# A change to a kernel

A Trainium2 kernel in Tile. Each change is traced through the code before it is run; then its result is given, and at the end why.

## The inputs

From the reference program:

~~~python
kernel_name = 'mk_recurrent_d2_jaxref_r8_4f5700'
~~~

The reference program's inputs, by name, type and shape:

~~~text
L0_attn_x: float32 [16, 256, 128]
L0_attn_Wq: float32 [128, 512]
L0_attn_Wk: float32 [128, 512]
L0_attn_Wv: float32 [128, 128]
L0_attn_Wg: float32 [128, 128]
L0_attn_Wgk1: float32 [128, 16]
L0_attn_Wgk2: float32 [16, 512]
L0_attn_bgk2: float32 [512]
L0_attn_Wo: float32 [128, 128]
L0_attn_gnw: float32 [32]
L0_ffn_Wg: float32 [8, 128]
L0_ffn_W1: float32 [8, 512, 128]
L0_ffn_b1: float32 [8, 512]
L0_ffn_Wo: float32 [128, 256]
L0_ffn_bo: float32 [128]
L1_attn_w_qkv: float32 [128, 384]
L1_attn_w_proj: float32 [128, 128]
L1_ffn_router_w: float32 [16, 128]
L1_ffn_router_bias: float32 [16]
L1_ffn_bank_mag: float32 [16, 128, 256]
L1_ffn_bank_freq: float32 [16, 128, 256]
L1_ffn_bank_phase: float32 [16, 256]
L1_ffn_bank_down: float32 [16, 256, 128]
L1_ffn_norm_w: float32 [128]
~~~

## The kernel

This version passes the check below. Parts that the changes do not touch are left out, as marked.

~~~python
import itertools
import math
from contextlib import ExitStack
import concourse.bass as bass
import concourse.tile as tile
from concourse import mybir
from concourse._compat import with_exitstack
from concourse.masks import make_causal_mask, make_identity, make_upper_triangular
F32 = mybir.dt.float32
I32 = mybir.dt.int32
BF16 = mybir.dt.bfloat16
AF = mybir.ActivationFunctionType
ALU = mybir.AluOpType
AX = mybir.AxisListType
PSUM = bass.MemoryType.PSUM
P = 128
D = 128
SEQ = 256
CH = 64
BT = 512
NTL = BT // P
NSQ = BT // SEQ
GH, DK, DV = 4, 128, 32
LOW = 16
E0, H0 = 8, 256
AH, AD = 16, 8
E1, H1 = 16, 256
CPB = 8
CP0 = 4
NCH1 = E1 * H1 // P
NT32 = 4096 // P
SLT0 = (2 * 4096 + E0 * (P - 1)) // P
SLT = (2 * 4096 + E1 * (P - 1)) // P
DX = D + 2
WROW = 2 * H1 + 2 * D + 2
FILL = 3
RATE = 0.93
NEG = -3.0e38
INV2PI = 1.0 / (2.0 * math.pi)
TWOPI = 6.283185
MAGIC = 12582912.0
LN_EXP = "natural_log_exp_and_others"
TRIG = "silu_and_others"
def bc(ap, shape):
    return ap.to_broadcast(shape)
def ib(ap, n):
    s = list(ap.shape)
    return ap.unsqueeze(len(s)).to_broadcast(s + [n])
# ... lines 49 to 56 left out
):
    nc = tc.nc
    NT = x.shape[0]
    NB = NT // BT
    cst = ctx.enter_context(tc.tile_pool(name="cst", bufs=1, side="left"))
    xv = x.rearrange("(b t p) d -> b p t d", p=P, t=NTL)
    ov = out.rearrange("(b t p) d -> b p t d", p=P, t=NTL)
    xs = [cst.tile([P, NTL, D], F32, tag=f"x{b}", name=f"x{b}") for b in range(NB)]
    xnx = [cst.tile([P, NTL, DX], F32, tag=f"xnx{b}", name=f"xnx{b}") for b in range(NB)]
    xns = [t[:, :, 0:D] for t in xnx]
    xnTs = [cst.tile([P, BT], F32, tag=f"xnT{b}", name=f"xnT{b}") for b in range(NB)]
    s_sbs = [t.rearrange("p (t d) -> p t d", t=NTL) for t in xnTs]
    nc.sync.dma_start(xs[0], xv[0])
    c0 = ctx.enter_context(ExitStack())
    w0p = c0.enter_context(tc.tile_pool(name="wl0", bufs=1, side="right"))
    sb_wq = w0p.tile([P, GH * DK], F32, name="sb_wq")
    sb_wk = w0p.tile([P, GH * DK], F32, name="sb_wk")
    sb_wvg = w0p.tile([P, 2 * D], F32, name="sb_wvg")
    sb_wgk1 = w0p.tile([P, GH * 32], F32, name="sb_wgk1")
    sb_wgk2 = w0p.tile([P, DK], F32, name="sb_wgk2")
    sb_wo = w0p.tile([P, D], F32, name="sb_wo")
    sb_gnw = w0p.tile([P, 1], F32, name="sb_gnw")
    sb_wg0 = w0p.tile([P, E0], F32, name="sb_wg0")
    sb_b1 = w0p.tile([P, E0, 4], F32, name="sb_b1")
    sb_wo0 = w0p.tile([P, H0 // P, D], F32, name="sb_wo0")
    sb_bo = w0p.tile([P, D], F32, name="sb_bo")
# ... lines 83 to 100 left out
    ident = cst.tile([P, P], F32, name="ident")
    make_identity(nc, ident)
    upper = cst.tile([P, P], F32, name="upper")
    make_upper_triangular(nc, upper, val=1.0, diag=True)
    causal = cst.tile([P, P], F32, name="causal")
    make_causal_mask(nc, causal, mask_val=NEG)
    rev = cst.tile([P, 16], F32, name="rev")
    nc.gpsimd.iota(rev, pattern=[[-1, 16]], base=16, channel_multiplier=0, allow_small_or_imprecise_dtypes=True)
    enum = cst.tile([P, 16], F32, name="enum")
    nc.gpsimd.iota(enum, pattern=[[1, 16]], base=0, channel_multiplier=0, allow_small_or_imprecise_dtypes=True)
    hmask = cst.tile([P, 4], F32, name="hmask")
# ... lines 112 to 114 left out
    one16 = cst.tile([P, 1], F32, name="one16")
    nc.vector.tensor_reduce(one16, ident.rearrange("p (s r) -> p r s", s=4)[:, LOW : LOW + 1, :], AX.X, ALU.add)
    eps5 = cst.tile([P, 1], F32, name="eps5")
    nc.gpsimd.memset(eps5, 1e-5)
    eps6 = cst.tile([P, 1], F32, name="eps6")
    nc.gpsimd.memset(eps6, 1e-6)
    rmask = w0p.tile([P, 2 * BT], F32, name="rmask")
    nc.gpsimd.memset(rmask, 1.0)
    nc.gpsimd.memset(rmask[:, 0 : 2 * BT : CH], 0.0)
    blk = w0p.tile([P, P], F32, name="blk")
# ... lines 125 to 127 left out
    ups = cst.tile([P, P], F32, name="ups")
    make_upper_triangular(nc, ups, val=1.0, diag=False)
    ones = cst.tile([P, P], F32, name="ones")
    nc.gpsimd.memset(ones, 1.0)
    tileno = cst.tile([P, 2 * NT32], F32, name="tileno")
    nc.gpsimd.iota(tileno, pattern=[[1, 2 * NT32]], base=0, channel_multiplier=0, allow_small_or_imprecise_dtypes=True)
    place = cst.tile([P, 1], F32, name="place")
    nc.gpsimd.iota(place, pattern=[[0, 1]], base=0, channel_multiplier=1, allow_small_or_imprecise_dtypes=True)
    places = cst.tile([P, P], F32, name="places")
    nc.gpsimd.iota(places, pattern=[[1, P]], base=0, channel_multiplier=0, allow_small_or_imprecise_dtypes=True)
    iot = cst.tile([P, SLT], F32, name="iot")
    nc.gpsimd.iota(iot, pattern=[[1, SLT]], base=0, channel_multiplier=0, allow_small_or_imprecise_dtypes=True)
    slotno = cst.tile([P, SLT], F32, name="slotno")
# ... lines 141 to 143 left out
    toks = [cst.tile([P, slt], I32, name=f"tok{lay}") for lay, slt in ((0, SLT0), (1, SLT))]
    rows = [cst.tile([P, slt], I32, name=f"row{lay}") for lay, slt in ((0, SLT0), (1, SLT))]
    seconds = [cst.tile([P, slt], F32, name=f"second{lay}") for lay, slt in ((0, SLT0), (1, SLT))]
    dram = ctx.enter_context(tc.tile_pool(name="dram", bufs=1, space=bass.MemoryType.DRAM))
    xnds, yds = [], []
    for lay, slt in ((0, SLT0), (1, SLT)):
        xnds.append(dram.tile([4096, DX], F32, name=f"xnd{lay}"))
        yds.append(dram.tile([2 * 4096 + slt * P, D], F32, name=f"yd{lay}"))
    SYNC = mybir.DependencyInfo(mybir.DependencyClass.Sync, mybir.DependencyReason.DATA)
    NOSYNC = mybir.DependencyInfo(mybir.DependencyClass.NoSync, mybir.DependencyReason.DATA)
    bank = dram.tile([E1, P, WROW], F32, name="bank")
    def bank_copies():
        yield nc.sync.dma_start(bank[:, :, 0:H1], freq)
        yield nc.sync.dma_start(bank[:, :, H1 : 2 * H1], mag)
        for c in range(H1 // P):
            cs = slice(2 * H1 + c * D, 2 * H1 + (c + 1) * D)
            yield nc.sync.dma_start(bank[:, :, cs], down[:, c * P : (c + 1) * P, :])
    sb_ph = cst.tile([P, NCH1], F32, name="sb_ph")
# ... lines 162 to 164 left out
    b1n = dram.tile([P, E0, 4], F32, name="b1n")
    nc.vector.tensor_scalar(sb_b1[:, :, 2:4], sb_b1[:, :, 2:4], -1.0, None, ALU.mult)
    nc.sync.dma_start(b1n, sb_b1)
    def staged(gens, ready=lambda b: True):
        gens, live, b = list(gens), [], 0
        while gens or live:
            if gens and ready(b):
                live.append(gens.pop(0))
                b += 1
            live = [g for g in live if next(g, g) is not g]
            yield
    def normed_T(pool, ps, b, on_act=False):
        xb, xn = xs[b], xns[b]
        mv = pool.tile([P, NTL, 2], F32, tag="mv", name="mv", bufs=3)
        for t in range(NTL):
            st = pool.tile([P, 6], F32, tag="st", name="st", bufs=2)
            nc.vector.bn_stats(st, xb[:, t, :])
            nc.vector.bn_aggr(mv[:, t, :], st)
        rs = pool.tile([P, NTL], F32, tag="rs", name="rs", bufs=3)
        nc.scalar.activation(rs, mv[:, :, 1], AF.Ln, bias=eps5)
        nc.scalar.activation(rs, rs, AF.Exp, scale=-0.5)
        if on_act:
            nb = pool.tile([P, NTL], F32, tag="nb", name="nb", bufs=3)
            nc.vector.scalar_tensor_tensor(nb, mv[:, :, 0], -1.0, rs, ALU.mult, ALU.mult)
        yield
        pt = ps[0].tile([P, NTL, P], F32, tag=ps[1], name="ptn")
# ... lines 191 to 202 left out
    def starts(pool, ne):
        rm = pool.tile([P, ne * NT32], F32, tag="rt_rm", name="rm")
        nc.gpsimd.memset(rm, 1.0)
        nc.gpsimd.memset(rm[:, 0 : ne * NT32 : NT32], 0.0)
        return rm
    def top_one(pool, s, ne, oh, m):
        nc.vector.tensor_reduce(m, s, AX.X, ALU.max)
        cand = pool.tile([P, NT32, ne], F32, tag="rt_c", name="rt_c")
        nc.vector.tensor_tensor(cand, s, ib(m, ne), ALU.is_equal)
        nc.vector.tensor_tensor(
            cand, cand, bc(rev[:, 16 - ne : 16].unsqueeze(1), [P, NT32, ne]), ALU.mult
        )
        cm = pool.tile([P, NT32], F32, tag="rt_m", name="rt_m")
        nc.vector.tensor_reduce(cm, cand, AX.X, ALU.max)
        nc.vector.tensor_tensor(oh, cand, ib(cm, ne), ALU.is_equal)
    def route(pool, ps, sc, ne, slt, lay, emap, rm, ptag, tkw):
        w_ = pool.tile([P, 2, NT32], F32, tag="rt_w", name="rt_w")
        w1_, w2_ = w_[:, 0, :], w_[:, 1, :]
        tv1 = pool.tile([P, NT32], F32, tag="rt_t1", name="rt_t1")
        tv2 = pool.tile([P, NT32], F32, tag="rt_t2", name="rt_t2")
        ohs = [pool.tile([P, NT32, ne], F32, tag=f"rt_oh{c}", name=f"rt_oh{c}") for c in range(2)]
# ... lines 224 to 253 left out
        msk = pool.tile([P, ne, NT32], F32, tag="rt_c", name="msk")
        nc.vector.tensor_tensor(msk.rearrange("p e n -> p n e"), ohs[0], ohs[1], ALU.add)
        cin = pool.tile([P, ne, NT32], F32, tag="rt_cin", name="cin")
# ... lines 257 to 260 left out
        pc = ps.tile([P, ne], F32, tag=ptag, name="pc")
        nc.tensor.matmul(pc, ones, cin[:, :, NT32 - 1], start=True, stop=True)
        cnt = pool.tile([P, ne], F32, tag="rt_cnt", name="rt_cnt")
        nc.vector.tensor_copy(cnt, pc)
        yield
        nt = pool.tile([P, ne], F32, tag="rt_nt", name="rt_nt")
        nc.vector.tensor_scalar(nt, cnt, 63.5, 1.0 / P, ALU.add, ALU.mult)
        nc.vector.tensor_scalar(nt, nt, MAGIC, MAGIC, ALU.add, ALU.subtract)
        inc = pool.tile([P, ne], F32, tag="rt_inc", name="rt_inc")
        nc.vector.tensor_tensor_scan(inc, ones[:, :ne], nt, 0.0, ALU.mult, ALU.add)
        base = pool.tile([P, ne], F32, tag="rt_base", name="rt_base")
# ... lines 272 to 274 left out
        rk = ps.tile([P, ne, NT32], F32, tag=ptag, name="rk")
# ... lines 276 to 278 left out
        slot = pool.tile([P, ne, NT32], F32, tag="rt_cin", name="slot")
        nc.vector.tensor_tensor(slot, rk, ib(base, NT32), ALU.add)
        ds = pool.tile([P, 2, NT32], F32, tag="rt_d", name="ds")
# ... lines 282 to 284 left out
        jt = pool.tile([P, 2, NT32], F32, tag="rt_j", name="jt")
# ... lines 286 to 289 left out
        ge = pool.tile([P, slt, ne], F32, tag="rt_ge", name="rt_ge")
        nc.vector.tensor_tensor(ge, bc(inc.unsqueeze(1), [P, slt, ne]), ib(iot[:, :slt], ne), ALU.is_le)
        em = pool.tile([P, slt], F32, tag="rt_em", name="rt_em")
        nc.vector.tensor_reduce(em, ge, AX.X, ALU.add)
        nc.vector.tensor_scalar(em, em, float(ne - 1), None, ALU.min)
        nc.vector.tensor_copy(emap, em[0:1, :])
        yield
        pT = ps.tile([P, 2, slt], F32, name="pT", **tkw)
        NH = NT32 // 4
        for c in range(2):
            for n0 in range(0, NT32, NH):
                ns = slice(n0, n0 + NH)
                ohp = pool.tile([P, NH, P], BF16, tag="rt_op", name="ohp", bufs=2)
                nc.vector.tensor_tensor(ohp, bc(places.unsqueeze(1), [P, NH, P]), ib(ds[:, c, ns], P), ALU.is_equal)
                ohj = pool.tile([P, NH, 2, slt], BF16, tag="rt_oj", name="ohj", bufs=2)
                hi, lo = ohj[:, :, 0, :], ohj[:, :, 1, :]
                nc.vector.tensor_tensor(hi, bc(iot[:, :slt].unsqueeze(1), [P, NH, slt]), ib(jt[:, c, ns], slt), ALU.is_equal)
                nc.scalar.activation(lo, hi, AF.Copy, scale=place)
                yield
                t0 = c * NT32 + n0
                nc.vector.tensor_tensor(hi, hi, ib(tileno[:, t0 : t0 + NH], slt), ALU.mult)
                for n in range(NH):
                    nc.tensor.matmul(
                        pT, ohp[:, n, :], ohj[:, n].rearrange("p a j -> p (a j)"), start=(t0 + n == 0),
                        stop=(t0 + n == 2 * NT32 - 1),
                    )
                yield
        tb = pool.tile([P, 2, slt], F32, tag="rt_tb", name="tb")
        nc.scalar.copy(tb, pT)
        row, tok = tb[:, 0, :], tb[:, 1, :]
        nc.vector.scalar_tensor_tensor(row, row, float(P), tok, ALU.mult, ALU.add)
        nc.vector.tensor_scalar(seconds[lay], row, 4096.0, None, ALU.is_ge)
        nc.vector.scalar_tensor_tensor(toks[lay], seconds[lay], -4096.0, row, ALU.mult, ALU.add)
        yield
        nc.vector.scalar_tensor_tensor(base, cnt, 2.0 * 4096 - 0.5, base, ALU.add, ALU.add)
        nc.vector.tensor_tensor(ge, ib(em, ne), bc(enum[:, :ne].unsqueeze(1), [P, slt, ne]), ALU.is_equal)
        nc.vector.tensor_tensor(ge, ge, bc(base.unsqueeze(1), [P, slt, ne]), ALU.mult)
        nc.vector.tensor_reduce(em, ge, AX.X, ALU.add)
        nc.vector.tensor_tensor(em, em, slotno[:, :slt], ALU.is_lt)
        nc.vector.tensor_tensor(em, em, slotno[:, :slt], ALU.mult)
        nc.vector.tensor_tensor(rows[lay], row, em, ALU.add)
        yield
    gives = ([], [])
    def slot_in(xg, lay, j, i):
        return nc.gpsimd.indirect_dma_start(
            out=xg[:, i, :], out_offset=None, in_=xnds[lay],
            in_offset=bass.IndirectOffsetOnAxis(ap=toks[lay][:, j : j + 1], axis=0),
        )
    def weigh(xg, lay, j0, n):
        return nc.vector.copy_predicated(
            xg[:, :n, D], seconds[lay][:, j0 : j0 + n].bitcast(I32), xg[:, :n, D + 1]
        )
    def slot_out(og, lay, j, i):
        give = nc.gpsimd.indirect_dma_start(
            out=yds[lay], out_offset=bass.IndirectOffsetOnAxis(ap=rows[lay][:, j : j + 1], axis=0),
            in_=og[:, i, :], in_offset=None,
        )
        tc.declare_no_dep(give.ins, group=f"gives{lay}", reason="results of different rows")
        tc.add_to_no_dep_group(f"gives{lay}", give.ins)
        gives[lay].append(give.ins)
        return give
    given, wanted, order, reached, turn = [], [], {}, [], [True]
    def passed(inst):
        reached[:] = [inst.ins.name]
    def behind(inst):
        for name in reached:
            tc.add_manual_dep(inst.ins, name, SYNC, reason="spread over other work")
    def pooled(inst, gives_=False):
        for other, name in order.items():
            if not (gives_ and other):
                tc.add_manual_dep(inst.ins, name, NOSYNC, reason="program order")
        order[gives_] = inst.ins.name
    def give(k):
        for args in given[:k]:
            inst = slot_out(*args)
            behind(inst)
            pooled(inst, True)
        del given[:k]
    def fetch(k):
        for args in wanted[:k]:
            inst = slot_in(*args)
            behind(inst)
            pooled(inst)
        del wanted[:k]
    def spread():
        turn[:] = [not turn[0]]
        if wanted and (turn[0] or not given):
            fetch(1)
        else:
            give(1)
    def results(pool, lay, b, tag="gg"):
        gg = pool.tile([P, 2, NTL, D], F32, tag=tag, name="gg")
        for c in range(2):
            r0 = c * 4096 + b * BT
            got = nc.sync.dma_start(gg[:, c], yds[lay][r0 : r0 + BT, :].rearrange("(t p) d -> p t d", p=P))
            for give in gives[lay]:
                tc.add_manual_dep(got.ins, give.name, SYNC, reason="results in rows")
        return gg
    def tile_expert(emap, j, ne):
        return nc.values_load(
            emap[0:1, j : j + 1], engines=[mybir.EngineType.SP], min_val=0, max_val=ne - 1,
            skip_runtime_bounds_check_because="clamped to the experts",
        )
    emap0 = cst.tile([1, SLT0], I32, name="emap0")
    emap1 = cst.tile([1, SLT], I32, name="emap1")
    w1p = ctx.enter_context(tc.tile_pool(name="wl1", bufs=1, side="left"))
    sb_wr = w1p.tile([P, E1], F32, name="sb_wr")
    sb_br = w1p.tile([P, E1], F32, name="sb_br")
    nc.sync.dma_start(sb_wr, wr)
    nc.gpsimd.dma_start(sb_br, br.partition_broadcast(P))
    sb_wqkv = w1p.tile([P, 3 * D], F32, name="sb_wqkv")
    sb_wproj = w1p.tile([P, D], F32, name="sb_wproj")
    sb_nw = w1p.tile([P, D], F32, name="sb_nw")
# ... lines 403 to 408 left out
    nc.gpsimd.dma_start(sb_nw, normw.partition_broadcast(P))
    c_ps = []
    ccmb = ctx.enter_context(ExitStack())
    ET = mybir.EngineType
    with ExitStack() as cg:
        big = cg.enter_context(tc.tile_pool(name="gbig", bufs=2, side="right"))
        wk_ = cg.enter_context(tc.tile_pool(name="gwk", bufs=2, side="right"))
        p2 = cg.enter_context(tc.tile_pool(name="gp2", bufs=1, space=PSUM))
        ps = cg.enter_context(tc.tile_pool(name="gps", bufs=2, space=PSUM))
        pa = cg.enter_context(tc.tile_pool(name="gpa", bufs=1, space=PSUM))
        a_bufs = []
        for i in range(2):
            a_sb = big.tile([P, GH, P], F32, tag=f"a{i}", name=f"a{i}", bufs=1)
# ... lines 422 to 424 left out
        def decays(b):
            xnT, s_sb = xnTs[b], s_sbs[b]
            p_low = ps.tile([P, BT], F32, tag="ps", name="p_low")
            nc.tensor.matmul(p_low, sb_wgk1, xnT, start=True, stop=True)
            lowT = wk_.tile([P, BT], F32, tag="lowT", name="lowT", bufs=1)
            nc.scalar.activation(lowT, p_low, AF.Identity, bias=one16)
            yield
            eg = big.tile([P, GH, BT], F32, tag="eg", name="eg", bufs=1)
            mid = wk_.tile([P, GH * NTL], F32, tag="mid", name="mid")
            zs, cums, eis = [], [], []
            def logs(u):
                pz = p2.tile([P, 2, BT], F32, tag="p2", name="pz")
                for c in range(2):
                    r = slice(32 * (2 * u + c), 32 * (2 * u + c) + 32)
                    nc.tensor.matmul(pz[:, c], sb_wgk2[r, :], lowT[r, :], start=True, stop=True)
                sp = wk_.tile([P, 2, BT], F32, tag="sp", name="sp")
                nc.scalar.activation(sp, pz, AF.Abs)
                nc.scalar.activation(sp, sp, AF.Exp, scale=-1.0)
                nc.scalar.activation(sp, sp, AF.Ln, bias=1.0)
                zs.append((pz, sp))
            def sums(u):
                pz, sp = zs[u]
                nc.vector.scalar_tensor_tensor(sp, pz, 0.0, sp, ALU.min, ALU.subtract)
                cum = wk_.tile([P, 2, BT], F32, tag="cum", name="cum")
# ... lines 449 to 458 left out
            def scales(u):
                nc.scalar.activation(eg[:, 2 * u : 2 * u + 2], cums[u], AF.Exp, scale=1.0 / 16.0)
                ei = wk_.tile([P, 2, BT], F32, tag="ei", name="ei")
                eis.append(ei)
                nc.scalar.activation(ei, cums[u], AF.Exp, scale=-1.0 / 16.0)
            qg = big.tile([P, GH, BT], F32, tag="qg", name="qg")
            kk = big.tile([P, GH, BT], F32, tag="kk", name="kk")
            def scaled(u, dst_, w_):
                hs = slice(2 * u, 2 * u + 2)
                pq = p2.tile([P, 2, BT], F32, tag="p2", name="pq")
                for c in range(2):
                    h = 2 * u + c
                    nc.tensor.matmul(pq[:, c], w_[:, h * DK : (h + 1) * DK], xnT, start=True, stop=True)
                if dst_ is qg:
                    passed(nc.vector.scalar_tensor_tensor(qg[:, hs], pq, DK**-0.5, eg[:, hs], ALU.mult, ALU.mult))
                else:
                    passed(nc.vector.tensor_tensor(kk[:, hs], pq, eis[u], ALU.mult))
# ... lines 476 to 493 left out
            v = wk_.tile([P, NTL, D], F32, tag="v", name="v")
            pv = ps.tile([P, NTL, D], F32, tag="ps", name="pv")
# ... lines 496 to 498 left out
            far = wk_.tile([P, GH, NSQ], F32, tag="far", name="far")
# ... lines 500 to 503 left out
            kg = big.tile([P, GH, NSQ, P], F32, tag="kg", name="kg", bufs=1)
# ... lines 505 to 508 left out
            pg = ps.tile([P, BT], F32, tag="ps", name="pg")
            nc.tensor.matmul(pg, sb_wvg[:, D : 2 * D], xnT, start=True, stop=True)
            sg = wk_.tile([P, BT], F32, tag="sg", name="sg")
# ... lines 512 to 517 left out
        def mixed(b):
            qg, kk, kg, v, sg, s_sb = held.pop(b)
            po = pa.tile([P, BT], F32, tag="po", name="po")
            for s in range(NSQ):
                for t in (2 * s, 2 * s + 1):
                    pA = ps.tile([P, GH, P], F32, tag="ps", name="pA")
# ... lines 524 to 530 left out
                pf = ps.tile([P, GH, P], F32, tag="ps", name="pf0")
# ... lines 532 to 534 left out
                a_off = wk_.tile([P, GH, P], F32, tag="aoff", name="aoff")
# ... lines 536 to 554 left out
            sq = wk_.tile([P, BT], F32, tag="sq", name="sq")
            nc.scalar.activation(sq, po, AF.Square)
            yield
            pss = ps.tile([P, BT], F32, tag="ps", name="pss")
# ... lines 559 to 562 left out
            yT = wk_.tile([P, BT], F32, tag="sq", name="yT")
# ... lines 564 to 566 left out
            p_s = ps.tile([P, NTL, D], F32, tag="ps", name="p_s")
# ... lines 568 to 572 left out
        def gated():
            for b in range(NB + 1):
                both = [decays(b)] if b < NB else []
                both += [mixed(b - 1)] if b else []
                while both:
                    for g in list(both):
                        if next(g, both) is both:
                            both.remove(g)
                        else:
                            yield
        def normed0(b, pn):
            yield from normed_T(wk_, (pn, "n"), b)
            pl = pn.tile([P, NTL, E0], F32, tag="n", name="plg")
            for t in range(NTL):
                nc.tensor.matmul(pl[:, t, :], xnTs[b][:, t * P : (t + 1) * P], sb_wg0, start=True, stop=True)
            nc.scalar.copy(sc0[:, b * NTL : (b + 1) * NTL, :], pl)
            yield
        def experts0(hp, pe_):
            batches = [(j0, min(CP0, SLT0 - j0)) for j0 in range(0, SLT0, CP0)]
            def loads(j0, n):
                wts, nbs = [], []
                for j in range(j0, j0 + n):
                    reg = tile_expert(emap0, j, E0)
                    wt = hp.tile([P, 2 * H0], F32, tag="wt0", name="wt0", bufs=6)
                    nc.sync.dma_start(wt, w1[:, bass.ds(reg, 1), :].rearrange("p e h -> p (e h)"))
                    nb = hp.tile([P, 4], F32, tag="nb0", name="nb0", bufs=8)
                    nc.sync.dma_start(nb, b1n[:, bass.ds(reg, 1), :].rearrange("p e h -> p (e h)"))
                    wts.append(wt)
                    nbs.append(nb)
                return wts, nbs
            def rows_in(j0, n):
                xg = hp.tile([P, CP0, DX], F32, tag="xg0", name="xg0", bufs=4)
                wanted.extend((xg, 0, j0 + i, i) for i in range(n))
                return xg
            def turned(xg, n):
                pt = pe_.tile([P, CP0, P], F32, tag="pe", name="pxt0", bufs=1)
                for i in range(n):
                    nc.tensor.transpose(pt[:, i, :], xg[:, i, 0:D], ident)
                xgT = hp.tile([P, CP0, P], F32, tag="xgT0", name="xgT0")
                nc.scalar.copy(xgT[:, :n, :], pt[:, :n, :])
                return xgT
# ... lines 614 to 619 left out
            for k, (j0, n) in enumerate(batches):
# ... lines 621 to 628 left out
                for i in range(n):
                    pf = pe_.tile([P, 4, P], F32, tag="pf", name="pf0", bufs=2)
# ... lines 631 to 634 left out
                    sg = hp.tile([P, 2, P], F32, tag="sg0", name="sg0", bufs=3)
# ... lines 636 to 641 left out
                    gt = hp.tile([P, 2, P], F32, tag="gt0", name="gt0", bufs=6)
                    for f in pend:
                        f()
                    def gate(i=i, pf=pf, sg=sg, gt=gt):
                        for c in range(2):
                            passed(nc.vector.scalar_tensor_tensor(
                                gt[:, c, :], pf[:, c, :], nbs[i][:, c : c + 1], sg[:, c, :], ALU.add, ALU.mult
                            ))
# ... lines 650 to 659 left out
                pe = pe_.tile([P, CP0, D], F32, tag="pe", name="pe0", bufs=1)
# ... lines 661 to 663 left out
                og = hp.tile([P, CP0, D], F32, tag="og0", name="og0")
                nc.vector.tensor_tensor(og[:, :n, :], pe[:, :n, :], bc(sb_bo.unsqueeze(1), [P, n, D]), ALU.add)
                weigh(xg, 0, j0, n)
                passed(nc.vector.tensor_tensor(og[:, :n, :], og[:, :n, :], ib(xg[:, :n, D], D), ALU.mult))
                given.extend((og, 0, j0 + i, i) for i in range(n))
                yield
            give(len(given))
        def combined(b):
            gg = results(cmb, 0, b)
            both = c_ps[0].tile([P, NTL, D], F32, tag=c_ps[1], name="both")
            for c in range(2):
                nc.tensor.matmul(both, ident, gg[:, c], start=(c == 0), stop=(c == 1))
            acc = cmb.tile([P, NTL, D], F32, tag="acc", name="acc")
            sl = cmb.tile([P, NTL, D], F32, tag="sl", name="sl")
            nc.scalar.activation(sl, both, AF.Exp, scale=-1.0)
            nc.scalar.activation(sl, sl, AF.Ln, bias=1.0)
            nc.scalar.activation(sl, sl, AF.Exp, scale=-1.0)
            nc.vector.tensor_tensor(acc, both, s_sbs[b], ALU.mult)
            yield
            nc.vector.tensor_tensor(sl, sl, acc, ALU.mult)
            nc.vector.tensor_tensor(xs[b], xs[b], sl, ALU.add)
            yield from normed_T(cmb, c_ps, b, True)
            pl = c_ps[0].tile([P, NTL, E1], F32, tag=c_ps[1], name="plg1")
            for t in range(NTL):
                nc.tensor.matmul(pl[:, t, :], xnTs[b][:, t * P : (t + 1) * P], sb_wr, start=True, stop=True)
            nc.vector.tensor_tensor(
                sc1[:, b * NTL : (b + 1) * NTL, :], pl, bc(sb_br.unsqueeze(1), [P, NTL, E1]), ALU.add
            )
            yield
        main = gated()
        with tc.manual_schedule(engines={ET.Activation, ET.PE, ET.DVE, ET.SP}):
            nc.scalar.preload_act_table_set(LN_EXP)
            with tc.tile_pool(name="gpn", bufs=2, space=PSUM) as pn, tc.tile_pool(name="grt", bufs=1, side="left") as rt:
                sc0 = rt.tile([P, NT32, E0], F32, name="sc0")
# ... lines 698 to 701 left out
                first = itertools.chain(
                    staged(normed0(b, pn) for b in range(1, NB)),
                    route(rt, pn, sc0, E0, SLT0, 0, emap0, rm0, "n", {"tag": "nT", "bufs": 1}),
                )
                for i, _ in enumerate(first):
                    if i % 2 or i >= NB:
                        next(main)
            hp0 = ExitStack()
            hp = hp0.enter_context(tc.tile_pool(name="ghp", bufs=2, side="right"))
            pe_ = hp0.enter_context(tc.tile_pool(name="gpe", bufs=1, space=PSUM))
            due = 0.0
            for _ in experts0(hp, pe_):
                spread()
                due += 1.0 / RATE
                while due >= 1.0:
                    due -= 1.0
                    next(main, None)
                    spread()
            hp0.close()
            cmb = ccmb.enter_context(tc.tile_pool(name="cmb", bufs=2, side="left"))
            sc1 = cmb.tile([P, NT32, E1], F32, name="sc1", bufs=1)
            with tc.tile_pool(name="gpc", bufs=2, space=PSUM) as pc_:
                c_ps[:] = [pc_, "pc"]
                cstream = staged([combined(b) for b in range(NB)], lambda b: b in mixed_)
                for _ in main:
                    next(cstream, None)
    c0.close()
    scale = 1.0 / math.sqrt(AD)
    with ExitStack() as c1:
        kp = c1.enter_context(tc.tile_pool(name="l1keep", bufs=1, side="right"))
        sb_wqk = []
        for name, c0_ in (("q", 0), ("k", D)):
            wa = kp.tile([P, 4, 32], F32, name=f"w{name}a")
            wb = kp.tile([P, 4, 32], F32, name=f"w{name}b")
# ... lines 736 to 740 left out
        mrow = kp.tile([P, 4], F32, name="mrow")
# ... lines 742 to 744 left out
        qmask = kp.tile([P, 4], F32, name="qmask")
# ... lines 746 to 748 left out
        identb = kp.tile([P, P], BF16, name="identb")
        nc.vector.tensor_copy(identb, ident)
        mq = kp.tile([P, P], BF16, name="mq")
# ... lines 752 to 755 left out
        for i in range(3):
            ng = kp.tile([P, 4, 32], F32, name=f"negm{i}")
            nc.vector.memset(ng, 0.0)
            negms.append(ng)
        for i in range(2):
            va = kp.tile([P, NTL, 4, 32], F32, name=f"va{i}")
            vb = kp.tile([P, NTL, 4, 32], F32, name=f"vb{i}")
# ... lines 763 to 766 left out
        def attention():
            NQ = NT32
            kept, qms, prs, yxs, ys, yTs, mxs = ({} for _ in range(7))
            def setup(b):
                xnT = xnTs[b]
                qT, kT = [None, None], [None, None]
                km = wk_.tile([P, 4, BT], F32, tag="km", name="km")
                kept[b] = (qT, kT, km, vas[b % 2], vbs[b % 2])
                def q_part(i):
                    pq = ps.tile([P, BT], F32, tag="ps", name="pq1")
                    nc.tensor.matmul(pq, wqs[i], xnT, start=True, stop=True)
                    qT[i] = wk_.tile([P, BT], F32, tag=f"qT{i}", name=f"qT{i}")
                    if early:
                        nc.scalar.copy(qT[i], pq)
                    else:
                        passed(nc.vector.tensor_copy(qT[i], pq))
                def k_part(i):
                    pk = ps.tile([P, BT], F32, tag="ps", name="pk1")
                    nc.tensor.matmul(pk, wks[i], xnT, start=True, stop=True)
                    kT[i] = wk_.tile([P, BT], F32, tag=f"kT{i}", name=f"kT{i}")
                    nc.scalar.activation(kT[i], pk, AF.Identity, bias=hmask[:, 3:4])
                    for j in range(2):
                        nc.vector.tensor_scalar(km[:, 2 * i + j, :], kT[i], hmask[:, j : j + 1], None, ALU.mult)
                def values():
                    pv = ps.tile([P, NTL, D], F32, tag="ps", name="pv1")
                    for t in range(NTL):
                        nc.tensor.matmul(
                            pv[:, t, :], xnT[:, t * P : (t + 1) * P], sb_wqkv[:, 2 * D : 3 * D], start=True, stop=True
                        )
                    va, vb = vas[b % 2], vbs[b % 2]
                    nc.vector.tensor_copy(va[:, :, :, 0:16], pv[:, :, 0:64].rearrange("p t (s r) -> p t s r", s=4))
                    nc.scalar.copy(vb[:, :, :, 0:16], pv[:, :, 64:P].rearrange("p t (s r) -> p t s r", s=4))
                return [lambda: k_part(0), lambda: q_part(0), lambda: k_part(1), lambda: q_part(1), values]
            def scores_q(i, u, kt):
# ... lines 801 to 806 left out
                S = pS.tile([P, 2, 4, P], F32, tag="S", name="Sq")
# ... lines 808 to 821 left out
                def maxima():
                    if diag and qi:
                        mxs[u] = wk_.tile([P, 2, 4], F32, tag="mx", name="mx", bufs=4)
                        passed(nc.vector.tensor_reduce(mxs[u], S, AX.X, ALU.max, negate=True))
                    else:
                        passed(nc.vector.tensor_reduce(ng, S, AX.X, ALU.max, negate=True))
                        if qi:
                            nc.vector.tensor_tensor(ng, ng, mxs.pop(u), ALU.min)
                later.append(maxima)
            def scores_k(i, u, kt, after):
# ... lines 832 to 834 left out
                if kt not in prs.setdefault(i, {}):
                    prs[i][kt] = wk_.tile([P, 4, 4, P], F32, tag="pr", name="pr", bufs=3)
                pr = prs[i][kt][:, 2 * u : 2 * u + 2]
                tk = slice((t - qi + kt) * P, (t - qi + kt + 1) * P)
                S = pS.tile([P, 2, 4, P], F32, tag="S", name="Sk")
# ... lines 840 to 849 left out
                def exps():
                    nc.scalar.activation(pr, S, AF.Exp, scale=scale)
                    if kt == qi:
                        pr_ = pr.rearrange("p s j q -> p (s j) q")
                        pooled(nc.gpsimd.affine_select(
                            pr_, pr_, pattern=[[0, 8], [1, P]], compare_op=ALU.is_ge, fill=0.0, base=0,
                            channel_multiplier=-1,
                        ))
                after.append(exps)
            def both(i, i2, u, kt, after):
                gens = [scores_q(i, u, kt)] if i < NQ else []
                gens += [scores_k(i2, 1 - u, kt, after)] if 0 <= i2 < NQ else []
                while gens:
                    gens = [g for g in gens if next(g, g) is not g]
            def queries(i):
# ... lines 865 to 867 left out
                pq = ps.tile([P, 2, P], F32, tag="ps", name="pqm")
# ... lines 869 to 873 left out
                qm = qms[i] = wk_.tile([P, 4, P], F32, tag="qm", name="qm")
# ... lines 875 to 878 left out
            def weighted(i):
# ... lines 880 to 882 left out
                yx = ps.tile([P, 4, P], F32, tag="ps", name="yx")
# ... lines 884 to 892 left out
                yt = yxs[i] = wk_.tile([P, 4, P], F32, tag="yt", name="yt")
                later.append(lambda: nc.scalar.copy(yt, yx) if early else passed(nc.vector.tensor_copy(yt, yx)))
            def normed(i):
                b, t = i // NTL, i % NTL
                yt = yxs.pop(i)
                pt = ps.tile([P, 4, P], F32, tag="ps", name="pyt1")
# ... lines 899 to 901 left out
                if t == 0:
                    ys[b] = wk_.tile([P, NTL, 4, 4, AD], F32, tag="y", name="y1", bufs=1)
                y = ys[b]
                def divided():
                    rec = wk_.tile([P, 4, 4], F32, tag="rec", name="rec")
                    nc.vector.reciprocal(rec, pt4[:, :, :, 16])
                    for j in range(2):
                        passed(nc.vector.tensor_tensor(
                            y[:, t, j::2], pt4[:, j::2, :, j * AD : (j + 1) * AD], ib(rec[:, j::2, :], AD), ALU.mult
                        ))
                later.append(divided)
            def turned(b):
                yf = ys.pop(b).rearrange("p t j s d -> p t (j s d)")
                pt = ps.tile([P, NTL, P], F32, tag="ps", name="pyT1")
                for t in range(NTL):
                    nc.tensor.transpose(pt[:, t, :], yf[:, t, :], ident)
                yTs[b] = wk_.tile([P, NTL, P], F32, tag="yT", name="yT1", bufs=1)
                nc.scalar.copy(yTs[b], pt)
            def projected(b):
                yT = yTs.pop(b)
                p_s = ps.tile([P, NTL, D], F32, tag="ps", name="p_s1")
                for t in range(NTL):
                    nc.tensor.matmul(p_s[:, t, :], yT[:, t, :], sb_wproj, start=True, stop=True)
                nc.scalar.copy(s_sbs[b], p_s)
                done.add(b)
            for f in setup(0):
                yield 0, f
            for i in range(NQ + 6):
# ... lines 930 to 957 left out
                for f in fill:
                    yield 0, f
                qms.pop(i - 2, None)
                yield 2, None
        def weights_of(j0, n):
            wts = []
            for j in range(j0, j0 + n):
                reg = tile_expert(emap1, j, E1)
                wt = hp.tile([P, WROW], F32, tag="wt", name="wt", bufs=CPB + 1)
                nc.sync.dma_start(wt, bank[bass.ds(reg, 1)].rearrange("e p w -> p (e w)"))
                wts.append(wt)
            return wts
        def rows_of(j0, n):
            xg = hp.tile([P, n, DX], F32, tag="xg", name="xg")
            wanted.extend((xg, 1, j0 + i, i) for i in range(n))
            return xg
        def experts(j0, n, wts, xg, fill):
            vs, ths, xgTs = [], [], []
            for i0 in range(0, n, 4):
                n4 = min(4, n - i0)
                pt = pf_.tile([P, 4, P], F32, tag="pf", name="pxt")
                for i in range(n4):
                    nc.tensor.transpose(pt[:, i, :], xg[:, i0 + i, 0:D], ident)
                xgT = hp.tile([P, 4, P], F32, tag="xgT", name="xgT", bufs=3)
# ... lines 982 to 985 left out
            for i0 in range(0, n, 2):
                m = 2 * min(2, n - i0)
                pf = pf_.tile([P, 4, P], F32, tag="pf", name="pf")
# ... lines 989 to 993 left out
                z = hp.tile([P, 4, P], F32, tag="z", name="z", bufs=2)
# ... lines 995 to 999 left out
                v = hp.tile([P, 4, P], F32, tag="v", name="vt", bufs=CPB // 2 + 1)
# ... lines 1001 to 1010 left out
            for i0 in range(0, n, 2):
                m = 2 * min(2, n - i0)
                pm = pf_.tile([P, 4, P], F32, tag="pf", name="pm")
# ... lines 1014 to 1019 left out
                th = hp.tile([P, 4, P], F32, tag="th", name="th", bufs=CPB // 2 + 1)
# ... lines 1021 to 1034 left out
            og = hp.tile([P, n, D], F32, tag="og", name="og", bufs=1)
            for i0 in range(0, n, 4):
                n4 = min(4, n - i0)
                fill(1)
                pe = pf_.tile([P, 4, D], F32, tag="pf", name="pe1")
# ... lines 1040 to 1045 left out
                nc.vector.tensor_tensor(
                    og[:, i0 : i0 + n4, :], pe[:, 0:n4, :], ib(xg[:, i0 : i0 + n4, D], D), ALU.mult
                )
                given.extend((og, 1, j0 + i, i) for i in range(i0, i0 + n4))
        def finished(b):
            gg = results(hp, 1, b, "xg")
            yield
            acc = hp.tile([P, NTL, D], F32, tag="v", name="acc1", bufs=CPB // 2 + 1)
            nc.vector.tensor_tensor(acc, gg[:, 0], gg[:, 1], ALU.add)
            sq = hp.tile([P, NTL, D], F32, tag="th", name="sq1", bufs=CPB // 2 + 1)
            ss = hp.tile([P, NTL], F32, tag="ss", name="ss1")
            for t in range(NTL):
                nc.scalar.activation(sq[:, t, :], acc[:, t, :], AF.Square, accum_out=ss[:, t : t + 1])
            nc.scalar.activation(ss, ss, AF.Ln, bias=eps6, scale=1.0 / D)
            nc.scalar.activation(ss, ss, AF.Exp, scale=-0.5)
            yield
            for t in range(NTL):
                nc.vector.scalar_tensor_tensor(
                    acc[:, t, :], acc[:, t, :], ss[:, t : t + 1], sb_nw, ALU.mult, ALU.mult
                )
            nc.scalar.activation(sq, acc, AF.Exp, scale=-1.0)
            nc.scalar.activation(sq, sq, AF.Ln, bias=1.0)
            nc.scalar.activation(sq, sq, AF.Exp, scale=-1.0)
            nc.vector.tensor_tensor(acc, acc, s_sbs[b], ALU.mult)
            yield
            nc.vector.tensor_tensor(sq, sq, acc, ALU.mult)
            nc.vector.tensor_tensor(sq, xs[b], sq, ALU.add)
            nc.sync.dma_start(ov[b], sq)
            yield
        wk_ = c1.enter_context(tc.tile_pool(name="l1wk", bufs=2, side="right"))
        pS = c1.enter_context(tc.tile_pool(name="l1pS", bufs=2, space=PSUM))
        ps = c1.enter_context(tc.tile_pool(name="l1ps", bufs=2, space=PSUM))
        pf_ = c1.enter_context(tc.tile_pool(name="l1pf", bufs=2, space=PSUM))
        pieces, ahead, later, done, early = attention(), [], [], set(), [True]
        def fill(n, exps=True):
            k = 0
            while k < n:
                spread()
                kind, f = ahead.pop() if ahead else next(pieces, (3, None))
                if kind != 1:
                    while later:
                        later.pop(0)()
                if kind == 3:
                    return False
                if kind == 1 and not exps:
                    ahead.append((kind, f))
                    return True
                if f is not None:
                    f()
                k += kind == 0
            return True
        ET = mybir.EngineType
        with tc.manual_schedule(engines={ET.Activation, ET.PE, ET.DVE, ET.SP}):
            nc.scalar.preload_act_table_set(LN_EXP)
            c_ps[:] = [pf_, "pf"]
            for _ in cstream:
                fill(3)
            with tc.tile_pool(name="rt1", bufs=1) as rt1:
                for _ in route(rt1, pf_, sc1, E1, SLT, 1, emap1, starts(rt1, E1), "pf", {"tag": "pf"}):
                    fill(1)
            ccmb.close()
            early.clear()
            hp = c1.enter_context(tc.tile_pool(name="l1h", bufs=2))
            batches = [(j0, min(CPB, SLT - j0)) for j0 in range(0, SLT, CPB)]
            got = weights_of(*batches[0]), rows_of(*batches[0])
            fetch(len(wanted))
            for k, (j0, n) in enumerate(batches):
                now, got = got, None
                if k + 1 < len(batches):
                    got = rows_of(*batches[k + 1])
                experts(j0, n, *now, fill)
                fetch(len(wanted))
                if got:
                    got = weights_of(*batches[k + 1]), got
# ... lines 1120 to 1125 left out
_OUT = ((16, 256, 128), "float32")
# ... lines 1127 to 1154 left out
def kernel(**inputs):
# ... lines 1156 to 1159 left out
    for name, a in _laid_out(inputs).items():
        arrays[f"in_{name}_dram"] = a
        args.append(
            nc.dram_tensor(f"in_{name}_dram", a.shape, mybir.dt.from_np(a.dtype), kind="ExternalInput").ap()
        )
    o = nc.dram_tensor("out_0_dram", (16 * 256, D), F32, kind="ExternalOutput").ap()
# ... lines 1166 to 1170 left out
~~~

## The check

Each version is built for the chip and then run in the instruction-level simulator with its race detector on. The run must end, and the outputs must be finite and agree with the reference within bounds. A version can fail by a data race, a semaphore race, a deadlock, NaN or inf, wrong values, a read of memory that it has not written, or a refusal by the build. The simulator fills memory that was never written with NaN and refuses most reads of bytes that still belong to an earlier tile. Tile gives a tile its slot at its first write; tiles of one tag take their slots in the order in which the code first writes them, while other ready work may be reordered; a deadlock over slots is found when the kernel is built.

## Change 1, to the kernel above

~~~diff
--- before.py
+++ after.py
@@ -34,7 +34,7 @@
 DX = D + 2
 WROW = 2 * H1 + 2 * D + 2
 FILL = 3
-RATE = 0.93
+RATE = 0.85
 NEG = -3.0e38
 INV2PI = 1.0 / (2.0 * math.pi)
 TWOPI = 6.283185
@@ -293,7 +293,7 @@
         nc.vector.tensor_reduce(em, ge, AX.X, ALU.add)
         nc.vector.tensor_scalar(em, em, float(ne - 1), None, ALU.min)
         nc.vector.tensor_copy(emap, em[0:1, :])
-        yield
+        yield "experts"
         pT = ps.tile([P, 2, slt], F32, name="pT", **tkw)
         NH = NT32 // 4
         for c in range(2):
@@ -302,12 +302,13 @@
                 ohp = pool.tile([P, NH, P], BF16, tag="rt_op", name="ohp", bufs=2)
                 nc.vector.tensor_tensor(ohp, bc(places.unsqueeze(1), [P, NH, P]), ib(ds[:, c, ns], P), ALU.is_equal)
                 ohj = pool.tile([P, NH, 2, slt], BF16, tag="rt_oj", name="ohj", bufs=2)
-                hi, lo = ohj[:, :, 0, :], ohj[:, :, 1, :]
+                lo = ohj[:, :, 1, :]
+                hi = pool.tile([P, NH, slt], BF16, tag="rt_oh", name="hi", bufs=2)
                 nc.vector.tensor_tensor(hi, bc(iot[:, :slt].unsqueeze(1), [P, NH, slt]), ib(jt[:, c, ns], slt), ALU.is_equal)
                 nc.scalar.activation(lo, hi, AF.Copy, scale=place)
                 yield
                 t0 = c * NT32 + n0
-                nc.vector.tensor_tensor(hi, hi, ib(tileno[:, t0 : t0 + NH], slt), ALU.mult)
+                nc.vector.tensor_tensor(ohj[:, :, 0, :], hi, ib(tileno[:, t0 : t0 + NH], slt), ALU.mult)
                 for n in range(NH):
                     nc.tensor.matmul(
                         pT, ohp[:, n, :], ohj[:, n].rearrange("p a j -> p (a j)"), start=(t0 + n == 0),
@@ -320,7 +321,7 @@
         nc.vector.scalar_tensor_tensor(row, row, float(P), tok, ALU.mult, ALU.add)
         nc.vector.tensor_scalar(seconds[lay], row, 4096.0, None, ALU.is_ge)
         nc.vector.scalar_tensor_tensor(toks[lay], seconds[lay], -4096.0, row, ALU.mult, ALU.add)
-        yield
+        yield "tokens"
         nc.vector.scalar_tensor_tensor(base, cnt, 2.0 * 4096 - 0.5, base, ALU.add, ALU.add)
         nc.vector.tensor_tensor(ge, ib(em, ne), bc(enum[:, :ne].unsqueeze(1), [P, slt, ne]), ALU.is_equal)
         nc.vector.tensor_tensor(ge, ge, bc(base.unsqueeze(1), [P, slt, ne]), ALU.mult)
@@ -408,6 +409,7 @@
             nc.sync.dma_start(sb_wproj[r : r + 32, :], wpa[j])
     nc.gpsimd.dma_start(sb_nw, normw.partition_broadcast(P))
     c_ps = []
+    csc1 = ctx.enter_context(ExitStack())
     ccmb = ctx.enter_context(ExitStack())
     ET = mybir.EngineType
     with ExitStack() as cg:
@@ -670,15 +672,14 @@
             give(len(given))
         def combined(b):
             gg = results(cmb, 0, b)
-            both = c_ps[0].tile([P, NTL, D], F32, tag=c_ps[1], name="both")
-            for c in range(2):
-                nc.tensor.matmul(both, ident, gg[:, c], start=(c == 0), stop=(c == 1))
+            yield
             acc = cmb.tile([P, NTL, D], F32, tag="acc", name="acc")
+            nc.vector.tensor_tensor(acc, gg[:, 0], gg[:, 1], ALU.add)
             sl = cmb.tile([P, NTL, D], F32, tag="sl", name="sl")
-            nc.scalar.activation(sl, both, AF.Exp, scale=-1.0)
+            nc.scalar.activation(sl, acc, AF.Exp, scale=-1.0)
             nc.scalar.activation(sl, sl, AF.Ln, bias=1.0)
             nc.scalar.activation(sl, sl, AF.Exp, scale=-1.0)
-            nc.vector.tensor_tensor(acc, both, s_sbs[b], ALU.mult)
+            nc.vector.tensor_tensor(acc, acc, s_sbs[b], ALU.mult)
             yield
             nc.vector.tensor_tensor(sl, sl, acc, ALU.mult)
             nc.vector.tensor_tensor(xs[b], xs[b], sl, ALU.add)
@@ -704,7 +705,7 @@
                     route(rt, pn, sc0, E0, SLT0, 0, emap0, rm0, "n", {"tag": "nT", "bufs": 1}),
                 )
                 for i, _ in enumerate(first):
-                    if i % 2 or i >= NB:
+                    if i % 2:
                         next(main)
             hp0 = ExitStack()
             hp = hp0.enter_context(tc.tile_pool(name="ghp", bufs=2, side="right"))
@@ -718,13 +719,17 @@
                     next(main, None)
                     spread()
             hp0.close()
+            psc1 = csc1.enter_context(tc.tile_pool(name="psc1", bufs=1, side="left"))
+            sc1 = psc1.tile([P, NT32, E1], F32, name="sc1")
             cmb = ccmb.enter_context(tc.tile_pool(name="cmb", bufs=2, side="left"))
-            sc1 = cmb.tile([P, NT32, E1], F32, name="sc1", bufs=1)
             with tc.tile_pool(name="gpc", bufs=2, space=PSUM) as pc_:
                 c_ps[:] = [pc_, "pc"]
                 cstream = staged([combined(b) for b in range(NB)], lambda b: b in mixed_)
-                for _ in main:
-                    next(cstream, None)
+                for _ in cstream:
+                    for _ in range(3):
+                        next(main, None)
+                    if next(main, main) is main:
+                        break
     c0.close()
     scale = 1.0 / math.sqrt(AD)
     with ExitStack() as c1:
@@ -963,12 +968,12 @@
             wts = []
             for j in range(j0, j0 + n):
                 reg = tile_expert(emap1, j, E1)
-                wt = hp.tile([P, WROW], F32, tag="wt", name="wt", bufs=CPB + 1)
+                wt = hx.tile([P, WROW], F32, tag="wt", name="wt", bufs=CPB + 1)
                 nc.sync.dma_start(wt, bank[bass.ds(reg, 1)].rearrange("e p w -> p (e w)"))
                 wts.append(wt)
             return wts
         def rows_of(j0, n):
-            xg = hp.tile([P, n, DX], F32, tag="xg", name="xg")
+            xg = hx.tile([P, n, DX], F32, tag="xg", name="xg")
             wanted.extend((xg, 1, j0 + i, i) for i in range(n))
             return xg
         def experts(j0, n, wts, xg, fill):
@@ -1048,7 +1053,7 @@
                 )
                 given.extend((og, 1, j0 + i, i) for i in range(i0, i0 + n4))
         def finished(b):
-            gg = results(hp, 1, b, "xg")
+            gg = results(hx, 1, b, "xg")
             yield
             acc = hp.tile([P, NTL, D], F32, tag="v", name="acc1", bufs=CPB // 2 + 1)
             nc.vector.tensor_tensor(acc, gg[:, 0], gg[:, 1], ALU.add)
@@ -1073,6 +1078,7 @@
             nc.sync.dma_start(ov[b], sq)
             yield
         wk_ = c1.enter_context(tc.tile_pool(name="l1wk", bufs=2, side="right"))
+        hx = c1.enter_context(tc.tile_pool(name="l1hx", bufs=2, side="right"))
         pS = c1.enter_context(tc.tile_pool(name="l1pS", bufs=2, space=PSUM))
         ps = c1.enter_context(tc.tile_pool(name="l1ps", bufs=2, space=PSUM))
         pf_ = c1.enter_context(tc.tile_pool(name="l1pf", bufs=2, space=PSUM))
@@ -1100,14 +1106,19 @@
             c_ps[:] = [pf_, "pf"]
             for _ in cstream:
                 fill(3)
+            ccmb.close()
+            batches = [(j0, min(CPB, SLT - j0)) for j0 in range(0, SLT, CPB)]
             with tc.tile_pool(name="rt1", bufs=1) as rt1:
-                for _ in route(rt1, pf_, sc1, E1, SLT, 1, emap1, starts(rt1, E1), "pf", {"tag": "pf"}):
+                for step in route(rt1, pf_, sc1, E1, SLT, 1, emap1, starts(rt1, E1), "pf", {"tag": "pf"}):
+                    if step == "experts":
+                        got = weights_of(*batches[0])
+                    if step == "tokens":
+                        got = got, rows_of(*batches[0])
+                        fetch(4)
                     fill(1)
-            ccmb.close()
+            csc1.close()
             early.clear()
             hp = c1.enter_context(tc.tile_pool(name="l1h", bufs=2))
-            batches = [(j0, min(CPB, SLT - j0)) for j0 in range(0, SLT, CPB)]
-            got = weights_of(*batches[0]), rows_of(*batches[0])
             fetch(len(wanted))
             for k, (j0, n) in enumerate(batches):
                 now, got = got, None
~~~

### Trace

1. Hunks in order.
 - `RATE` 0.93 to 0.85: more `main` steps per `experts0` step.
 - `route` yields "experts" after `emap` and "tokens" after `toks`.
 - `hi` becomes its own bf16 tile, tag `rt_oh`, 2 buffers; the product goes into `ohj[:, :, 0, :]`.
 - New stack `csc1`, entered in `ctx` before `ccmb`; it will hold pool `psc1` with `sc1`.
 - `combined`: PSUM tile `both` and its two matmuls go; a yield follows `results`, and a DVE add fills `acc`.
 - `first` loop: `main` advances on odd i only.
 - The tail loop is now driven by `cstream`, with four `main` steps per round.
 - Tags `wt` and `xg` move from `hp` to the new right-side pool `hx`; `cmb` closes before `route`, and batch 0 is loaded inside `route`.

2. Does the faster rate starve a slot or a row load? Each `experts0` step now brings 1/0.85 = 1.18 `main` steps instead of 1.075, each with a `spread()`. Rows are fetched and results given sooner in program order. The lookahead lines are partly left out; the printed change adds spreads and removes none in that loop.

3. `hi` and `ohj`, trip 0: DVE writes `hi`, ACT writes `lo` (now the first write of `ohj`), DVE writes the other half, PE reads both. All four writers and readers are on tracked tiles. Trip 2 needs the slots of trip 0: the matmuls of trip 0 precede trip 2's ACT write, and trip 0's DVE product precedes trip 2's `hi` write. At trip 7 the same holds. Both halves are written before PE reads. Tag `rt_oh` differs from `rt_oh0` and `rt_oh1`. Tile numbers to 63 and places to 127 are exact in bf16, so rounding is closed as well.

4. `combined`: `acc` = gg[0] + gg[1], both SBUF inputs at partition 0, so the same-quadrant condition the Trainium skill gives for VectorE holds. ACT reads `acc`, then `nc.vector.tensor_tensor(acc, acc, s_sbs[b], ALU.mult)` overwrites it; Tile orders that WAR. Block b loads `gg` in its round 1 and reads it in round 2; `staged` starts one block per round, so gg(b+2) comes after the reads of gg(b): two buffers suffice. `acc` and `sl` live in rounds 2 and 3, also fitting two buffers. The PSUM tag has one user fewer. The matmul start/stop pair is removed whole, with no accumulation left behind.

5. `first` loop: fewer `main` steps are taken while `normed0` runs, so `decays(b)` comes no earlier relative to the writes of `xnTs[b]`. Closed in the safe direction.

6. Tail loop: can `main` stay unfinished? `cstream` cannot end until block 7 is in `mixed_`, since `staged` keeps yielding while `gens` is non-empty. Each round of the loop calls `next` on `main` four times. If `main` ends first, the break leaves the generator suspended but named, and `for _ in cstream: fill(3)` resumes it. `c_ps` is a list mutated in place, and `normed_T` reads `ps[0]` when it gets there, so the later PSUM pool is used.

7. Could attention read `xnTs[0]` before `combined(0)` rewrites it? Layer 1's first `fill(3)` emits `k_part(0)`. `combined(0)` needs round 1 load, 2 sum, 3 statistics, 4 or 5 transpose. So roughly four rounds must fall in the tail loop, which means about 13 or more `main` steps left there. Estimate: the `first` loop now gives about 16 steps instead of about 29; with some 90 `experts0` yields the new rate gives back about 9. So the remainder is about what it was or slightly larger. Taking about 20 yields per block for `decays` plus `mixed`, the total is near 160 to 180 and the remainder some tens. The yield counts are partly left out; the estimate leaves enough rounds but does not prove it. Later blocks follow one per round, while attention needs many pieces per block.

8. Early weights: `nc.vector.tensor_copy(emap, em[0:1, :])` precedes `yield "experts"`, so SP's `values_load` has a tracked producer. Eight `wt` tiles fit nine buffers. `toks[lay]` is written before `yield "tokens"`; `fetch(4)` reads only that and `xnds[1]`, whose writers `route` traces earlier. The other four rows come through `spread()` or `fetch(len(wanted))` before `experts`. `rows[1]` is used only by gives after the route. `behind` and `pooled` name earlier instructions, so among themselves they form no cycle.

9. Does `hx` name anything not yet made? It is opened before any call of `weights_of`, `rows_of` or `finished`. `hp` is rebound before `experts`. Pool nesting: `psc1`, then `cmb`; `cmb` closes, `rt1` opens and closes, `csc1` closes: last in, first out. `sc1` outlives the route, and `hx` closes in order on `c1`.

10. Space during route, against 208 KiB. `hx`: 9×3,104 (3,080 padded to 32 B) + 2×4,160 = 36,256 bytes. The later phase already held these plus the rest of `l1h`: og 4,096, xgT 6,144, z 4,096, v 10,240, th 10,240, ss 64 = 34,880, and that phase fitted. The route phase replaces those 34,880 by `sc1` 2,048 and `rt1`. Printed `rt1` tiles: rm 2,048, c 2,048, m 128, w 256, t1/t2 256, oh0/1 4,096, cin 2,048, four smalls 256, d and j 512, ge 5,056, em 320, op 4,096, oj 5,056, oh 2,560, tb 640 = 29,376. Sum 31,424 under 34,880, a margin of 3,456 bytes; tiles in left-out `route` lines could only matter beyond that. With `cmb` instead (about 16.7 KB plus `sc1`) the total is smaller. In layer 0, `grt` grows by 2,304 to about 21.5 KB, below `ghp`'s 38 KB, which occupies the same phase budget later. PSUM pools do not grow.

11. Does spread parity endanger `og` (one buffer)? `turn` may start flipped, shifting at most one give per run of alternation. The fill counts inside `experts` are left out; `given` is drained alternately and fully once `wanted` is empty. No printed line shows a shortage.

12. Weighing: no certain fault is found. The riskiest access is attention's first read of `xnTs[0]` against `combined(0)`, closed by the tail loop's rounds only on estimate; next is the route's space margin, closed by the sum in step 10. The early expert load is closed by the order of `tensor_copy(emap, ...)` and the yield. The forecast is a pass.

Verdict before the run: it passes the check (chance of passing: 79 in 100).

### Result

The version passed the check. It also gave the right result on a Trainium2 chip.

## Why change 1 passed

A near version read memory that it had not written, or went out of bounds:

~~~text
RuntimeError: Attempt to read data for sbuf tensor tok1_180 (id: 60) accessed memory that's uninitialized
~~~

From that version to this one:

~~~diff
--- before.py
+++ after.py
@@ -1112,6 +1112,7 @@
                 for step in route(rt1, pf_, sc1, E1, SLT, 1, emap1, starts(rt1, E1), "pf", {"tag": "pf"}):
                     if step == "experts":
-                        got = weights_of(*batches[0]), rows_of(*batches[0])
+                        got = weights_of(*batches[0])
                     if step == "tokens":
+                        got = got, rows_of(*batches[0])
                         fetch(4)
                     fill(1)
~~~

It holds because no layer-1 row enters `wanted` before `toks[1]` has been written. `spread()` runs inside every `fill(1)` of the route loop, and `fetch` turns each entry of `wanted` into a gather whose offsets are `toks[lay][:, j : j + 1]`.

The near version called `rows_of(*batches[0])` at step "experts". Eight entries were then waiting. `given` had been emptied by `give(len(given))` at the end of `experts0`, so each `spread()` would fetch one row. Between "experts" and the write of `toks[lay]` the route loop runs 16 more yields (two choices, four groups, two yields each), so the gathers were traced ahead of the only writer of those offsets. The message names `tok1_180`, which is `toks[1]`, as uninitialized.

Here `got = got, rows_of(*batches[0])` stands under `step == "tokens"`, a yield placed after `nc.vector.scalar_tensor_tensor(toks[lay], ...)`. Each gather then follows a tracked writer. `weights_of` may stay at "experts", since the only route result it reads is `emap1`, written just before that yield.

The rule comes from the code and the message: Tile can order a read after a write only if the write was traced first.

The trace in hindsight. Step 8 decided it: `toks[lay]` is written before `yield "tokens"`, and of the route's results the early weights need only `emap`. It did not follow the path through `fill` and `spread()` that makes an earlier `rows_of` fatal; step 12 ranked other risks above it.

Steps 2, 7 and 11 rested partly on left-out lines, and step 7 on estimated yield counts. The pass settles those doubts for this version: layer 1 reads the right `xnTs[0]`, and `og` causes no deadlock. It also settles the space question of step 10, whose recounted sums, 36,256, 34,880, 29,376 and the 3,456-byte margin, agree with the printed shapes.

To carry over. When a prefetch moves into a generator's steps, check every helper that drains its queue, here `spread()` inside `fill`, and confirm that the offsets' writer is traced before the first entry is queued, not merely before the explicit `fetch`.
